# A change to a kernel

A Trainium2 kernel in raw Bass. Each change is traced through the code before it is run; then its result is given, and at the end why.

## The inputs

The reference program's inputs, by name, type and shape:

~~~text
x: float32 [16, 256, 512]
ctx_512: float32 [16, 256, 128]
L0_attn_Wq: float32 [3, 512, 512]
L0_attn_Wk: float32 [3, 512, 512]
L0_attn_Wv: float32 [3, 512, 512]
L0_attn_fc_w: float32 [512, 512]
L0_attn_fc_b: float32 [512]
L0_xattn_Wq: float32 [512, 512]
L0_xattn_Wkv_expand: float32 [1024, 128]
L0_xattn_Wout: float32 [512, 512]
L0_ffn_gate_w: float32 [64, 512]
L0_ffn_w_gate: float32 [64, 512, 352]
L0_ffn_w_up: float32 [64, 512, 352]
L0_ffn_w_down: float32 [64, 352, 512]
L0_ffn_sh_gate: float32 [704, 512]
L0_ffn_sh_up: float32 [704, 512]
L0_ffn_sh_down: float32 [512, 704]
~~~

## The kernel

This version passes the check below. Parts that the changes do not touch are left out, as marked.

~~~python
import math
from contextlib import ExitStack
import concourse.bass as bass
from concourse import mybir
F32 = mybir.dt.float32
F16 = mybir.dt.float16
U32 = mybir.dt.uint32
ALU = mybir.AluOpType
ACT = mybir.ActivationFunctionType
AX = mybir.AxisListType
P = 128
B, N, E = 16, 256, 512
T = B * N
H = 3
NH, HD, L = 16, 32, 128
NX, F, TOPK, CAP = 64, 352, 6, 128
FS = 2 * F
EC = E // P
NB = N // P
FC = 3
F_START = [0, P, F - P]
SC6 = 6
S_START = [0, P, 2 * P, 3 * P, 4 * P, FS - P]
EPS = 1e-5
W_SCALE = 64.0
SLOTS = NX * CAP
DUMMY = T
NO_SLOT = 16384.0
PASSES = [(0, 0), (0, 1), (1, 0)]
class Memory:
    def __init__(self, nc, stack):
        self.nc, self.stack = nc, stack
    def sb(self, name, shape, dt):
        return self.stack.enter_context(self.nc.sbuf_tensor(name, shape, dt))
    def ps(self, name, shape, dt):
        return self.stack.enter_context(self.nc.psum_tensor(name, shape, dt))
    def sem(self, name):
        return self.nc.alloc_semaphore(name)
def own_wait(eng, taken):
    eng.sem_inc(taken, 1)
def inverse_root(dve, link, out, variance, tmp):
    v, bits, t = tmp[:, 0], tmp[:, 1], tmp[:, 2]
    link(dve.tensor_scalar(v, variance, EPS, None, ALU.add))
    link(dve.tensor_scalar(bits.bitcast(U32), v.bitcast(U32), 1, None, ALU.logical_shift_right))
    link(dve.tensor_scalar(out.bitcast(U32), bits.bitcast(U32), -1.0, float(0x5F3759DF), ALU.mult, ALU.add))
    for _ in range(3):
        link(dve.tensor_tensor(t, out, out, ALU.mult))
        link(dve.scalar_tensor_tensor(t, t, -0.5, v, ALU.mult, ALU.mult))
        link(dve.scalar_tensor_tensor(out, t, 1.5, out, ALU.add, ALU.mult))
def build(nc, x, xT, ctxT, wq, wk, wv, fcT, fcb, xwqT, wkvT, woutT, gateT, w_gate, w_up, w_down,
          sgT, suT, sdT, out):
    x2_d = nc.dram_tensor("x2_rows", (T + CAP, E), F32).ap()
    x2T_d = nc.dram_tensor("x2_transposed", (T // P, P, 2 * EC * P), F16).ap()
    table_d = nc.dram_tensor("slot_table", (SLOTS, 2), U32).ap()
    moe_d = nc.dram_tensor("expert_sums", (T + CAP, E), F32).ap()
    with ExitStack() as outer:
# ... lines 57 to 64 left out
        with ExitStack() as s:
            mem = Memory(nc, s)
            w = dict(
                A=mem.sb("A_split", [P, 2, H, EC, E], F16),
                M=mem.sb("M_split", [P, 2, H, EC, E], F16),
# ... lines 70 to 86 left out
            with ExitStack() as t:
                attend(nc, Memory(nc, t), ident, w, z_cols, x, xT, ctxT, x2_d, x2T_d, table_d, moe_d)
        with ExitStack() as s:
            experts(nc, Memory(nc, s), ident, z, w_gate, w_up, w_down, x2_d, x2T_d, table_d, moe_d, stage,
                    sgT, suT, sdT)
        with ExitStack() as s:
            finish(nc, Memory(nc, s), moe_d, z, out)
def prepare(nc, mem, ident, w, z_cols, wq, wk, wv, fcT, fcb, xwqT, wkvT, woutT, gateT):
    NSTAGE = 4
# ... lines 96 to 105 left out
    def rows(a):
        return a.rearrange("(c p) n -> p c n", p=P)
# ... lines 108 to 117 left out
    def operands_split(kind, h):
        return 2 + 3 * h if kind == "M" else 4 + 3 * h
# ... lines 120 to 127 left out
    def at(n):
        src, dst, cols = items[n]
        st = stage[:, n % NSTAGE, 0:cols]
        return st.rearrange("p (c n) -> p c n", c=src.shape[1]), dst
    with nc.Block() as block:
        @block.sync
        def _(sp):
            for n in range(len(items)):
                if n >= NSTAGE:
                    sp.wait_ge(low, n - NSTAGE + 1)
                sp.dma_start(at(n)[0], items[n][0]).then_inc(staged[n % NSTAGE], 16)
            sp.dma_start(w["bias"][:, :], fcb.rearrange("(a n) -> a n", a=1).broadcast_to([P, E]))\
              .then_inc(bias_in, 16)
            sp.wait_ge(bias_in, 16)
# ... lines 142 to 145 left out
            def then_wait(ins):
                ins.then_inc(step, 1)
                done[0] += 1
                pool.wait_ge(step, done[0])
# ... lines 150 to 166 left out
            pool.iota(w["iota"][:, :], pattern=[[1, NX]], base=0, channel_multiplier=0,
                      allow_small_or_imprecise_dtypes=True).then_inc(const, 1)
            pool.iota(w["first"][:, :], pattern=[[CAP, NX]], base=0, channel_multiplier=0,
                      allow_small_or_imprecise_dtypes=True).then_inc(const, 1)
            pool.iota(w["token"][:, :], pattern=[[P, NB]], base=0, channel_multiplier=1,
                      allow_small_or_imprecise_dtypes=True).then_inc(const, 1)
            then_wait(pool.iota(empty_id[:, :], pattern=[[0, NX]], base=DUMMY, channel_multiplier=1,
                                allow_small_or_imprecise_dtypes=True))
            then_wait(pool.memset(w["empty"][:, :, :].bitcast(F32), 0.0))
            pool.tensor_copy(w["empty"][:, :, 0], empty_id[:, :]).then_inc(const, 1)
            pool.wait_ge(const, 9)
        @block.scalar
        def _(act):
            def split(n):
                act.wait_ge(staged[n % NSTAGE], 16 * (n // NSTAGE + 1))
                src, dst = at(n)
                act.activation(dst(0), src, ACT.Copy, scale=W_SCALE).then_inc(high, 1)
            n = 0
            for j, (kind, h, c) in enumerate(folds):
                while n < min(len(items), operands_split(kind, h) + (c + 1) // 2):
                    split(n)
                    n += 1
                act.wait_ge(folded, j + 1)
                act.activation(w[kind][:, 0, h, c, :], bank[j % 4][:, :], ACT.Copy,
                               scale=1.0 / W_SCALE ** 2).then_inc(fold_high, 1)
            while n < len(items):
                split(n)
                n += 1
            act.wait_ge(high, len(items))
            act.wait_ge(fold_high, len(folds))
        @block.vector
        def _(dve):
            def split(n):
                dve.wait_ge(high, n + 1)
                src, dst = at(n)
                dve.scalar_tensor_tensor(dst(1), src, W_SCALE, dst(0), ALU.mult, ALU.subtract)\
                   .then_inc(low, 1)
            n = 0
            for j, (kind, h, c) in enumerate(folds):
                while n < min(len(items), operands_split(kind, h) + (c + 1) // 2):
                    split(n)
                    n += 1
                dve.wait_ge(fold_high, j + 1)
                dve.scalar_tensor_tensor(w[kind][:, 1, h, c, :], bank[j % 4][:, :], 1.0 / W_SCALE ** 2,
                                         w[kind][:, 0, h, c, :], ALU.mult, ALU.subtract)\
                   .then_inc(fold_low, 1)
            while n < len(items):
                split(n)
                n += 1
            dve.wait_ge(low, len(items))
            dve.wait_ge(fold_low, len(folds))
        @block.tensor
        def _(pe):
            for j, (kind, h, c) in enumerate(folds):
                pe.wait_ge(low, operands_split(kind, h))
                if j >= 4:
                    pe.wait_ge(fold_low, j - 3)
                left = (vs if kind == "M" else qs)
                right = fs if kind == "M" else ks
                k = 0
                for d in range(EC):
                    for a, b in PASSES:
                        moving = right[:, b, d, :] if kind == "M" else right[:, b, h, d, :]
                        last = pe.matmul(bank[j % 4][:, :], left[:, a, h, d, c * P:(c + 1) * P], moving,
                                         start=(k == 0), stop=(k == 3 * EC - 1))
                        k += 1
                last.then_inc(folded, 1)
BODY = [
    ("Y", 0, 0), ("Y", 0, 1), ("V", 0, 0), ("V", 0, 1), ("T", 0, 0), ("T", 1, 0), ("K", 0, 0),
    ("K", 1, 0), ("TX", 0, 0), ("TX", 1, 0), ("Q", 0, 0), ("Q", 1, 0), ("R", 0, 0), ("C", 0, 0),
    ("C", 1, 0), ("CT", 0, 0), ("M", 0, 0), ("S", 0, 0), ("S", 0, 1), ("M", 1, 0), ("S1", 0, 0),
    ("Y", 1, 0), ("M", 2, 0), ("Y", 1, 1), ("M", 3, 0), ("V", 1, 0), ("S2", 0, 0), ("S", 1, 0),
    ("S", 1, 1), ("S1", 1, 0), ("V", 1, 1), ("MT", 0, 0), ("MT", 1, 0), ("RM", 0, 0), ("S2", 1, 0),
    ("Y", 2, 0), ("ST", 0, 0), ("Y", 2, 1), ("P", 0, 0), ("ST", 1, 0), ("RS", 0, 0), ("P", 1, 0),
    ("V", 2, 0), ("AV", 0, 0), ("ST", 2, 0), ("OM", 0, 0), ("S", 2, 0), ("S", 2, 1), ("S1", 2, 0),
    ("P", 2, 0), ("AV", 1, 0), ("ST", 3, 0), ("OM", 1, 0), ("V", 2, 1), ("S2", 2, 0), ("P", 3, 0),
    ("AV", 2, 0), ("OM", 2, 0), ("O", 0, 0), ("AV", 3, 0), ("OM", 3, 0), ("O", 1, 0), ("OUT", 0, 0),
    ("OUT", 1, 0), ("LN", 0, 0),
]
A_STEPS = {"Y", "V", "S", "S1", "S2", "O"}
X_READER = [s for s in BODY if s[0] in ("Y", "V", "S")][-1]
C_STEPS = {"TX", "R", "RM", "CT", "RS"}
RING_STEPS = {"Y", "V", "S", "O", "T", "Q", "K", "C", "MT", "AV", "OUT", "TX", "R", "CT"}
SPLIT_STEPS = {"Y", "V", "T", "Q", "K", "C", "TX"}
RING = 4
RING_A, RING_B, RING_C = 20, 16, 4
LINKS_A, LINKS_B, LINKS_C, LINKS_LN = 6, 4, 12, 14
def done_before(i, per_a, per_b=0, per_c=0):
    if isinstance(i, int):
        return per_a * min(i, B) + per_b * min(max(i - 1, 0), B) + per_c * min(max(i - 2, 0), B)
    return i * (per_a + per_b + per_c) - (per_b + 2 * per_c)
def attend(nc, mem, ident, w, spare, x, xT, ctxT, x2_d, x2T_d, table_d, moe_d):
    x_in = mem.sb("x_in", [P, NB, E], F32)
    xT_in = mem.sb("xT_in", [P, EC, N], F32)
    c_in = mem.sb("ctx_in", [P, N], F32)
    xb = mem.sb("x_plus_bias", [P, NB, E], F32)
    xs = mem.sb("xT_split", [P, 2, EC, N], F16)
    cs = mem.sb("ctx_split", [P, 2, N], F16)
    e32 = mem.sb("exp_scores", [P, NB, N], F32)
    ws = mem.sb("weights_split", [P, 2, H, NB, N], F16)
    srow = mem.sb("score_rows", [P, NB, 4], F32)
    pre = mem.sb("pre_norm", [P, NB, E], F32)
    stats = mem.sb("stats", [P, 2 * NB, 6], F32)
    mv = mem.sb("mean_var", [P, 2 * NB, 2], F32)
    rstd = mem.sb("rstd", [P, 2 * NB], F32)
    root_tmp = mem.sb("root_tmp", [P, 3, 2 * NB], F32)
    x1 = mem.sb("x1", [P, NB, E], F32)
    x1s = mem.sb("x1T_split", [P, 2, EC, N], F16)
    q = mem.sb("q_split", [P, 2, EC, N], F16)
    k = mem.sb("k_split", [P, 2, EC, N], F16)
    cv = mem.sb("cv_split", [P, 2, NB, E], F16)
    mx = mem.sb("maxima", [P, NB, P], F32)
    mT = mem.sb("maxima_T", [P, N], F16)
    at_col = [0]
    def spare_cols(n):
        at_col[0] += n
        return spare[:, at_col[0] - n:at_col[0]]
    p32 = spare_cols(2 * 4 * (N + P)).rearrange("p (s r n) -> p s r n", s=2, r=4)
    ps = spare_cols(2 * 4 * (N + P)).bitcast(F16).rearrange("p (s a r n) -> p s a r n", s=2, a=2, r=4)
    v = spare_cols(H * NB * E).bitcast(F16).rearrange("p (a h t n) -> p a h t n", a=2, h=H, t=NB)
    os_ = spare_cols(EC * N).bitcast(F16).rearrange("p (a c n) -> p a c n", a=2, c=EC)
    x2s = spare_cols(NB * EC * P).bitcast(F16).rearrange("p (t a c n) -> p t a c n", t=NB, a=2, c=EC)
    hot = spare_cols(NB * TOPK * NX).rearrange("p (t k n) -> p t k n", t=NB, k=TOPK)
    hit = spare_cols(NB * TOPK * NX).rearrange("p (t k n) -> p t k n", t=NB, k=TOPK)
    y = spare_cols(EC * N).bitcast(F16).rearrange("p (a c n) -> p a c n", a=2, c=EC)
    pre2 = spare_cols(NB * E).rearrange("p (t n) -> p t n", t=NB)
    x2 = spare_cols(NB * E).rearrange("p (t n) -> p t n", t=NB)
    rden = mem.sb("inv_denominator", [P, N], F32)
    o32 = mem.sb("cross_out", [P, 2, N], F32)
    lg = mem.sb("logits", [P, NB, NX], F32)
    ex = mem.sb("exp_logits", [P, NB, NX], F32)
    top = mem.sb("top8", [P, NB, 8], F32)
    topi = mem.sb("top8_index", [P, NB, 8], U32)
    topf = mem.sb("top8_index_float", [P, NB, 8], F32)
    etop = mem.sb("exp_top8", [P, NB, 8], F32)
    rrow = mem.sb("router_rows", [P, NB, 4], F32)
    chosen = mem.sb("chosen", [P, NB, NX], F16)
    total = mem.sb("chosen_before", [P, NX], F16)
    over = mem.sb("over_capacity", [P, NB, NX], F32)
    slot = mem.sb("slots", [P, NB, NX], F32)
    slotk = mem.sb("slot_of_choice", [P, NB, TOPK], F32)
    sloti = mem.sb("slot_of_choice_int", [P, NB, TOPK], U32)
    rec = mem.sb("table_records", [P, NB, TOPK, 2], U32)
    bank = [mem.ps(f"ring{n}", [P, 512], F32) for n in range(RING)]
    quad = mem.ps("quad", [P, 4, 512], F32)
    xT_loaded, ctx_loaded, x_loaded = mem.sem("xT_loaded"), mem.sem("ctx_loaded"), mem.sem("x_loaded")
# ... lines 313 to 315 left out
    free = mem.sem("ring_free")
    smax = mem.sem("score_max")
    sexp = mem.sem("score_exp")
    whigh = mem.sem("attention_weight_high")
    wready = mem.sem("attention_weights_ready")
# ... lines 321 to 332 left out
    chosen_ready = mem.sem("chosen_ready")
    rec_ready = mem.sem("records_ready")
    scattered = mem.sem("records_scattered")
    rec_used = mem.sem("records_used")
    dve_step = mem.sem("dve_step")
    xfer = mem.sem("pool_high_half")
    taken = mem.sem("waits_taken")
    FULL = lambda steps: {s: n for n, s in enumerate(x for x in steps if x[0] in RING_STEPS)}
    SPLIT = lambda steps: {s: n for n, s in enumerate(x for x in steps if x[0] in SPLIT_STEPS)}
    class Body:
        def __init__(self, i):
            self.i = i
            self.a = not (isinstance(i, int) and i >= B)
            self.b = not (isinstance(i, int) and not 1 <= i <= B)
            self.c = not (isinstance(i, int) and i < 2)
            self.steps = [s for s in BODY if
                          (self.a if s[0] in A_STEPS else self.c if s[0] in C_STEPS else
                           self.a or self.b if s[0] == "LN" else self.b)]
            self.ring, self.split = FULL(self.steps), SPLIT(self.steps)
        def is_(self, i):
            return isinstance(self.i, int) and self.i == i
        def job(self, *step):
            return done_before(self.i, RING_A, RING_B, RING_C) + (self.ring[step] + 1)
        def last_job(self, *step):
            steps = [s for s in BODY if s in FULL(BODY) and (s[0] in A_STEPS or not self.is_(1))]
            after = len(steps) - 1 - steps.index(step)
            return done_before(self.i, RING_A, RING_B, RING_C) - after
        def high(self, *step):
            return done_before(self.i, 12, 8, 2) + (self.split[step] + 1)
        def n(self, per_a, per_b, per_c, extra):
            return done_before(self.i, per_a, per_b, per_c) + extra
        def bank(self, *step):
            return bank[self.ring[step] % RING]
        def reuse(self, eng, *step):
            j = self.ring[step]
            if not (self.is_(0) and j < RING):
                eng.wait_ge(free, done_before(self.i, RING_A, RING_B, RING_C) + (j - RING + 1))
    def bodies(eng, emit):
        emit(Body(0))
        emit(Body(1))
        with eng.Fori(2, B) as i:
            emit(Body(i))
        emit(Body(B))
        emit(Body(B + 1))
    x_d = x.rearrange("(t p) e -> p t e", p=P)
    xT_d = xT.rearrange("(c p) t -> p c t", p=P)
    with nc.Block() as block:
        @block.sync
        def _(sp):
            def fills():
                sp.dma_start(table_d.rearrange("(e p) c -> p e c", p=CAP), w["empty"][:, :, :])\
                  .then_inc(slots_empty, 16)
                n = 0
                for r in range(0, T, 2 * P):
                    sp.dma_start(moe_d[r:r + 2 * P, :].rearrange("(p r) n -> p (r n)", r=2), w["zeros"][:, :])\
                      .then_inc(filled, 16)
                    n += 1
                for d in (moe_d, x2_d):
                    sp.dma_start(d[T:T + CAP, :], w["zeros"][:, 0:E]).then_inc(filled, 16)
                    n += 1
                return n
            filling = [0]
            def emit(b):
                i = b.i
                if b.a:
                    if not b.is_(0):
                        sp.wait_ge(xT_split, b.n(1, 0, 0, 0))
                    sp.dma_start(xT_in[:, :, :], xT_d[:, :, bass.ds(i * N, N)]).then_inc(xT_loaded, 16)
                if b.b:
                    if not b.is_(1):
                        sp.wait_ge(ctx_split_, b.n(0, 1, 0, 0))
                    sp.dma_start(c_in[:, :], ctxT[:, bass.ds((i - 1) * N, N)]).then_inc(ctx_loaded, 16)
                if b.a:
                    if not b.is_(0):
                        sp.wait_ge(xb_ready, b.n(1, 0, 0, 0))
                    sp.dma_start(x_in[:, :, :], x_d[:, bass.ds(i * NB, NB), :]).then_inc(x_loaded, 16)
                if b.c:
                    sp.wait_ge(ln2, b.n(0, 0, 1, 1))
                    sp.dma_start(x2_d[bass.ds((i - 2) * N, N), :].rearrange("(t p) e -> p t e", p=P),
                                 x2[:, :, :]).then_inc(x2_stored, 16)
                    sp.wait_ge(free, b.job("TX", 1, 0))
                    sp.dma_start(x2T_d[bass.ds((i - 2) * NB, NB), :, :].rearrange("t p n -> p t n"),
                                 x2s[:, :, :, :, :].rearrange("p t a c n -> p t (a c n)"))\
                      .then_inc(x2T_stored, 16)
                if b.is_(0):
                    filling[0] = fills()
            sp.sem_inc(x2_stored, 1)
            sp.sem_inc(x2T_stored, 1)
            bodies(sp, emit)
            sp.wait_ge(x2_stored, 16 * B + 1)
            sp.wait_ge(x2T_stored, 16 * B + 1)
            sp.wait_ge(filled, 16 * filling[0])
        @block.gpsimd
        def _(pool):
            def emit(b):
                if b.a:
                    pool.wait_ge(xT_loaded, b.n(16, 0, 0, 16))
                    if not b.is_(0):
                        pool.wait_ge(full, b.last_job(*X_READER))
                    own_wait(pool, taken)
                    pool.tensor_copy(xs[:, 0, :, :], xT_in[:, :, :]).then_inc(xfer, 1)
                    pool.wait_ge(xfer, b.n(1, 1, 0, 1))
                    pool.tensor_tensor(xs[:, 1, :, :], xT_in[:, :, :], xs[:, 0, :, :], ALU.subtract)\
                        .then_inc(xT_split, 1)
                if b.b:
                    pool.wait_ge(ctx_loaded, b.n(0, 16, 0, 16))
                    if not b.is_(1):
                        pool.wait_ge(full, b.last_job("C", 1, 0))
                    own_wait(pool, taken)
                    pool.tensor_copy(cs[:, 0, :], c_in[:, :]).then_inc(xfer, 1)
                    pool.wait_ge(xfer, b.n(1, 1, 0, 2 if b.a else 1))
                    pool.tensor_tensor(cs[:, 1, :], c_in[:, :], cs[:, 0, :], ALU.subtract)\
                        .then_inc(ctx_split_, 1)
                if b.a:
                    pool.wait_ge(x_loaded, b.n(16, 0, 0, 16))
                    if not b.is_(0):
                        pool.wait_ge(ln1, b.n(1, 0, 0, 0))
                    for t in range(NB):
                        last = pool.tensor_tensor(xb[:, t, :], x_in[:, t, :], w["bias"][:, :], ALU.add)
                    last.then_inc(xb_ready, 1)
                if b.b:
                    for g in range(EC):
                        pool.wait_ge(pexp, b.n(0, 4, 0, g + 1))
                        own_wait(pool, taken)
                        pool.affine_select(
                            out=p32[:, g % 2, :, 0:2 * P], in_=p32[:, g % 2, :, 0:2 * P],
                            compare_op=ALU.is_ge, fill=0.0, base=0, pattern=[[0, 4], [0, 2], [1, P]],
                            channel_multiplier=-1).then_inc(pmask, 1)
                if b.c:
                    pool.wait_ge(rec_ready, b.n(0, 0, 1, 1))
                    own_wait(pool, taken)
                    for tb in range(NB):
                        for c in range(TOPK):
                            pool.indirect_dma_start(
                                table_d, bass.IndirectOffsetOnAxis(ap=sloti[:, tb, c:c + 1], axis=0),
                                rec[:, tb, c, :], None, bounds_check=SLOTS - 1, oob_is_err=False)\
                                .then_inc(scattered, 16)
                if b.is_(0):
                    pool.wait_ge(slots_empty, 16)
                    pool.sem_inc(rec_used, 1)
                if b.c:
                    pool.wait_ge(scattered, 16 * NB * TOPK * b.n(0, 0, 1, 1))
                    pool.sem_inc(rec_used, 1)
            bodies(pool, emit)
            pool.wait_ge(scattered, 16 * NB * TOPK * B)
        @block.tensor
        def _(pe):
            def product(out_, left, right, chunks, inc=None):
                n = 0
                for c in range(chunks):
                    for a, b in PASSES:
                        last = pe.matmul(out_, left(a, c), right(b, c), start=(n == 0),
                                         stop=(n == 3 * chunks - 1))
                        n += 1
                return last
            def emit(b):
                for s in b.steps:
                    name, g, h = s
                    if s in b.ring:
                        b.reuse(pe, *s)
                        o = b.bank(*s)
                    if name == "Y":
                        if h == 0 and g == 0:
                            pe.wait_ge(xT_split, b.n(1, 0, 0, 1))
                        for l in range(2):
                            f = 2 * h + l
                            last = product(o[:, l * N:(l + 1) * N],
                                           lambda a, c: w["A"][:, a, g, c, f * P:(f + 1) * P],
                                           lambda a, c: xs[:, a, c, :], EC)
                    elif name == "V":
                        last = product(o[:, :], lambda a, c: xs[:, a, c, h * P:(h + 1) * P],
                                       lambda a, c: w["M"][:, a, g, c, :], EC)
                    elif name == "S":
                        pe.wait_ge(free, b.job("Y", g, 1))
                        last = product(o[:, 0:N], lambda a, c: xs[:, a, c, h * P:(h + 1) * P],
                                       lambda a, c: y[:, a, c, :], EC)
                    elif name == "O":
                        pe.wait_ge(free, b.job("V", H - 1, 1))
                        pe.wait_ge(wready, b.n(H, 0, 0, H))
                        last = product(o[:, :],
                                       lambda a, c: ws[:, a, c // NB, c % NB, g * P:(g + 1) * P],
                                       lambda a, c: v[:, a, c // NB, c % NB, :], H * NB)
                    elif name in ("T", "TX"):
                        src = x1 if name == "T" else x2
                        pe.wait_ge(ln1 if name == "T" else ln2, b.n(0, 1, 0, 1) if name == "T" else b.n(0, 0, 1, 1))
                        for l in range(2):
                            for t in range(NB):
                                last = pe.transpose(o[:, (l * NB + t) * P:(l * NB + t + 1) * P],
                                                    src[:, t, (2 * g + l) * P:(2 * g + l + 1) * P],
                                                    ident[:, :])
                    elif name == "Q":
                        pe.wait_ge(free, b.job("T", 1, 0))
                        for l in range(2):
                            d = 2 * g + l
                            last = product(o[:, l * N:(l + 1) * N],
                                           lambda a, c: w["xwq"][:, a, c, d * P:(d + 1) * P],
                                           lambda a, c: x1s[:, a, c, :], EC)
                    elif name == "K":
                        if g == 0:
                            pe.wait_ge(ctx_split_, b.n(0, 1, 0, 1))
                        for l in range(2):
                            d = 2 * g + l
                            last = product(o[:, l * N:(l + 1) * N],
                                           lambda a, c: w["wkv"][:, a, d * P:(d + 1) * P],
                                           lambda a, c: cs[:, a, :], 1)
                    elif name == "C":
                        last = product(o[:, :], lambda a, c: cs[:, a, g * P:(g + 1) * P],
                                       lambda a, c: w["wkv"][:, a, E:2 * E], 1)
                    elif name == "M":
# ... lines 542 to 553 left out
                        last.then_inc(quad_full, 1)
                    elif name == "MT":
                        pe.wait_ge(quad_max, b.n(0, 4, 0, 4))
                        last = pe.transpose(o[:, 0:P], mx[:, g, :], ident[:, :])
                    elif name == "ST":
                        if g == 0:
                            pe.wait_ge(free, b.job("MT", 1, 0))
                        else:
                            pe.wait_ge(pexp, b.n(0, 4, 0, g))
                        for lo, hi, k0, q0 in ((0, P, P, P), (P, P + N, 0, 0)):
                            for n, (a, c) in enumerate(PASSES):
                                for r in range(4):
                                    rows = slice(32 * r, 32 * r + 32)
                                    pe.matmul(quad[:, r, lo:hi], k[rows, a, g, k0:k0 + P],
                                              q[rows, c, g, q0:N], start=(n == 0), stop=False)
                            for r in range(4):
                                rows = slice(32 * r, 32 * r + 32)
                                last = pe.matmul(quad[:, r, lo:hi], w["pick"][rows, g, :],
                                                 mT[rows, q0:N], start=False, stop=True)
                        last.then_inc(quad_full, 1)
                    elif name == "AV":
                        pe.wait_ge(pready, b.n(0, 4, 0, g + 1))
                        if g == 0:
# ... lines 577 to 601 left out
                    elif name == "R":
                        pe.wait_ge(free, b.job("TX", 1, 0))
                        for t in range(NB):
                            last = product(o[:, t * NX:(t + 1) * NX],
                                           lambda a, c: x2s[:, t, a, c, :],
                                           lambda a, c: w["gate"][:, a, c, :], EC)
                    elif name == "CT":
                        pe.wait_ge(chosen_ready, b.n(0, 0, 1, 1))
                        pe.matmul(o[:, 0:NX], w["before"][:, :], chosen[:, 0, :], start=True, stop=False)
                        pe.matmul(o[:, 0:NX], w["ones"][:, :], total[:, :], start=False, stop=True)
                        pe.matmul(o[:, NX:2 * NX], w["before"][:, :], chosen[:, 1, :], start=True, stop=False)
                        pe.matmul(o[:, NX:2 * NX], w["ones"][:, :], total[:, :], start=False, stop=False)
                        last = pe.matmul(o[:, NX:2 * NX], w["ones"][:, :], chosen[:, 0, :], start=False, stop=True)
                    if s in b.ring:
                        last.then_inc(full, 1)
# ... lines 617 to 633 left out
        SC = 1.0 / math.sqrt(E)
        @block.scalar
        def _(act):
            def emit(b):
                for s in b.steps:
# ... lines 639 to 645 left out
                    elif name == "S":
# ... lines 647 to 649 left out
                        act.activation(e32[:, h, :], b.bank(*s)[:, 0:N], ACT.Exp, scale=SC,
                                       bias=srow[:, h, 1:2], accum_out=srow[:, h, 2:3]).then_inc(sexp, 1)
                    elif name == "S1":
                        for t in range(NB):
                            act.wait_ge(free, b.job("S", g, t))
                            act.activation(ws[:, 0, g, t, :], e32[:, t, :], ACT.Copy,
                                           scale=srow[:, t, 3:4]).then_inc(whigh, 1)
                    elif name == "ST":
                        act.wait_ge(quad_full, b.n(0, 8, 0, 4 + g + 1))
                        if not (b.is_(1) and g < 2):
                            act.wait_ge(pready, b.n(0, 4, 0, g - 1))
                        act.activation(p32[:, g % 2, :, :], quad[:, :, 0:N + P], ACT.Exp).then_inc(pexp, 1)
                    elif name == "P":
                        act.wait_ge(pmask, b.n(0, 4, 0, g + 1))
                        if g >= 2:
                            act.wait_ge(full, b.job("AV", g - 2, 0))
                        act.activation(ps[:, g % 2, 0, :, :], p32[:, g % 2, :, :], ACT.Copy).then_inc(phigh, 1)
                    elif name == "OM":
                        act.wait_ge(free, b.job("AV", g, 0))
                        act.activation(os_[:, 0, g, :], o32[:, g % 2, :], ACT.Copy).then_inc(ohigh, 1)
                    elif name == "RM":
                        act.wait_ge(rmax, b.n(0, 0, 1, 1))
                        for t in range(NB):
# ... lines 673 to 678 left out
        def _(dve):
# ... lines 680 to 683 left out
            def emit(b):
                links[0] = 0
                def link(ins):
                    ins.then_inc(dve_step, 1)
                    links[0] += 1
                    dve.wait_ge(dve_step, done_before(b.i, LINKS_A, LINKS_B, LINKS_C) + b.i * LINKS_LN + (1 + links[0]))
                def norm(parts):
# ... lines 691 to 693 left out
                    link(last)
                    own_wait(dve, taken)
                    for n, _, _ in rows:
                        last = dve.bn_aggr(mv[:, n, :], stats[:, n, :])
# ... lines 698 to 704 left out
                for s in b.steps:
                    name, g, h = s
                    o = b.bank(*s) if s in b.ring else None
                    if s in b.split:
                        dve.wait_ge(high, b.high(*s))
# ... lines 710 to 718 left out
                    elif name == "S":
                        dve.wait_ge(full, b.job(*s))
                        link(dve.reduce_max(srow[:, h, 0:1], o[:, 0:N], axis=AX.X))
                        dve.tensor_scalar(srow[:, h, 1:2], srow[:, h, 0:1], -SC, None, ALU.mult)\
                           .then_inc(smax, 1)
                    elif name == "S1":
                        for t in range(NB):
                            dve.wait_ge(sexp, b.n(2 * H, 0, 0, 2 * g + t + 1))
                            dve.reciprocal(srow[:, t, 3:4], srow[:, t, 2:3]).then_inc(free, 1)
                    elif name == "S2":
                        dve.wait_ge(whigh, b.n(2 * H, 0, 0, 2 * g + 2))
                        for t in range(NB):
# ... lines 731 to 749 left out
                    elif name == "M":
                        dve.wait_ge(quad_full, b.n(0, 8, 0, g + 1))
                        own_wait(dve, taken)
                        for qb, lo, n in ((0, 0, P), (1, P, N)):
                            for r in range(4):
# ... lines 755 to 758 left out
                        last.then_inc(quad_max, 1)
                    elif name == "MT":
                        dve.wait_ge(full, b.job(*s))
                        dve.tensor_copy(mT[:, g * P:(g + 1) * P], o[:, 0:P]).then_inc(free, 1)
                    elif name == "P":
                        dve.wait_ge(phigh, b.n(0, 4, 0, g + 1))
                        dve.tensor_tensor(ps[:, g % 2, 1, :, :], p32[:, g % 2, :, :], ps[:, g % 2, 0, :, :],
                                          ALU.subtract).then_inc(pready, 1)
                    elif name == "AV":
                        dve.wait_ge(full, b.job(*s))
                        link(dve.reciprocal(rden[:, :], o[:, N:2 * N]))
                        dve.tensor_tensor(o32[:, g % 2, :], o[:, 0:N], rden[:, :], ALU.mult)\
                           .then_inc(free, 1)
                    elif name == "OM":
                        dve.wait_ge(ohigh, b.n(0, 4, 0, g + 1))
                        dve.tensor_tensor(os_[:, 1, g, :], o32[:, g % 2, :], os_[:, 0, g, :], ALU.subtract)\
# ... lines 775 to 779 left out
                    elif name == "R":
# ... lines 781 to 783 left out
                        dve.wait_ge(free, b.job(*s))
                        own_wait(dve, taken)
                        for t in range(NB):
                            last = dve.max(top[:, t, :], lg[:, t, :])
                        link(last)
                        dve.tensor_scalar(rrow[:, :, 0:1], top[:, :, 0:1], -1.0 / W_SCALE, None, ALU.mult)\
                           .then_inc(rmax, 1)
                        for t in range(NB):
# ... lines 792 to 794 left out
                        for t in range(NB):
                            last = dve.tensor_tensor(
                                hot[:, t, :, :], w["iota"][:, :].unsqueeze(1).to_broadcast([P, TOPK, NX]),
                                topf[:, t, 0:TOPK].unsqueeze(2).to_broadcast([P, TOPK, NX]), ALU.is_equal)
                        link(last)
                        for t in range(NB):
                            with nc.allow_low_precision(reason="the sum is 0 or 1"):
                                last = dve.tensor_reduce(
                                    chosen[:, t, :], hot[:, t, :, :].rearrange("p k e -> p e k"),
                                    axis=AX.X, op=ALU.add)
                        last.then_inc(chosen_ready, 1)
                    elif name == "RM":
                        dve.wait_ge(rec_used, b.n(0, 0, 1, 1))
                        dve.wait_ge(rexp, b.n(0, 0, 2 * NB, 2 * NB))
                        link(dve.reciprocal(rrow[:, :, 2:3], rrow[:, :, 1:2]))
                        for t in range(NB):
                            dve.tensor_scalar(rec[:, t, :, 1].bitcast(F32), etop[:, t, 0:TOPK], rrow[:, t, 2:3],
                                              1.0 / W_SCALE, ALU.mult, ALU.mult)
                            last = dve.tensor_copy(rec[:, t, :, 0], w["token"][:, t:t + 1].to_broadcast([P, TOPK]))
                        link(last)
                        link(dve.tensor_scalar(w["token"][:, :], w["token"][:, :], float(N), None, ALU.add))
                    elif name == "CT":
                        dve.wait_ge(full, b.job(*s))
                        count = o[:, 0:NB * NX].rearrange("p (t n) -> p t n", t=NB)
# ... lines 819 to 823 left out
                        link(dve.tensor_tensor(total[:, :], total[:, :], chosen[:, 1, :], ALU.add))
                    elif name == "RS":
                        dve.wait_ge(free, b.job("CT", 0, 0))
                        link(dve.tensor_tensor(slot[:, :, :], slot[:, :, :], over[:, :, :], ALU.add))
                        for t in range(NB):
                            last = dve.tensor_tensor(hit[:, t, :, :], hot[:, t, :, :],
                                                     slot[:, t, :].unsqueeze(1).to_broadcast([P, TOPK, NX]),
                                                     ALU.mult)
                        link(last)
                        link(dve.tensor_reduce(slotk[:, :, :], hit[:, :, :, :], axis=AX.X, op=ALU.add))
                        dve.tensor_copy(sloti[:, :, :], slotk[:, :, :]).then_inc(rec_ready, 1)
                assert links[0] == LINKS_A * b.a + LINKS_B * b.b + LINKS_C * b.c + LINKS_LN * (b.a or b.b)
            bodies(dve, emit)
MOE = [
# ... lines 838 to 841 left out
MOE_JOBS = {s: n for n, s in enumerate(x for x in MOE if not x[0].startswith("W"))}
MOE_BANK = [n % 8 for n in range(16)] + [3]
MOE_SPLITS = [s for s in MOE if s[0] in ("X", "HT", "SHT")]
MOE_GATES = [s for s in MOE if s[0] in ("G", "SG")]
MOE_UPS = [s for s in MOE if s[0] in ("U", "SU")]
MOE_WEIGHTS = [s for s in MOE if s[0].startswith("W")]
def experts(nc, mem, ident, z, w_gate, w_up, w_down, x2_d, x2T_d, table_d, moe_d, shared_stage,
            sgT, suT, sdT):
    BODIES = T // P
    NJ = len(MOE_JOBS)
    HALF = FS // 2
    assert NX == 2 * BODIES and HALF <= 512 and len(MOE_BANK) == NJ
    shared = dict(SG=mem.sb("shared_gate", [P, 2, EC, FS], F16), SU=mem.sb("shared_up", [P, 2, EC, FS], F16),
                  SD=mem.sb("shared_down", [P, 2, SC6, E], F16))
    wf = dict(WG=mem.sb("gate_in", [P, 2, EC * F], F32), WU=mem.sb("up_in", [P, 2, EC * F], F32),
              WD=mem.sb("down_in", [P, 2, FC * E], F32))
    wh = dict(WG=mem.sb("w_gate_split", [P, 2, 2, EC * F], F16), WU=mem.sb("w_up_split", [P, 2, 2, EC * F], F16),
              WD=mem.sb("w_down_split", [P, 2, 2, FC * E], F16))
# ... lines 860 to 887 left out
    added = mem.sem("expert_added")
    taken = mem.sem("waits_taken_3")
    def count(order, i, step):
        return i * len(order) + (order.index(step) + 1)
    def job(i, *step):
        return i * NJ + (MOE_JOBS[step] + 1)
    def bank_of(step):
        return banks[MOE_BANK[MOE_JOBS[step]]]
    def reuse(eng, i, step, first):
        j = MOE_JOBS[step]
        earlier = [n for n in range(j) if MOE_BANK[n] == MOE_BANK[j]]
        if earlier:
            eng.wait_ge(free, i * NJ + (earlier[-1] + 1))
        elif not first:
            before = max(n for n in range(NJ) if MOE_BANK[n] == MOE_BANK[j])
            eng.wait_ge(free, i * NJ + (before + 1 - NJ))
    def bodies(eng, emit):
        emit(0, True)
        with eng.Fori(1, BODIES) as i:
            emit(i, False)
    with nc.Block() as block:
        @block.sync
        def _(sp):
            sp.dma_start(records[:, :, :], table_d.rearrange("(e p) c -> p e c", p=CAP)).then_inc(records_in, 16)
            def emit(i, first):
                if first:
# ... lines 914 to 916 left out
                for s in range(2):
# ... lines 918 to 924 left out
                    for k, a in (("WG", w_gate), ("WU", w_up)):
                        if not first:
                            sp.wait_ge(w_low, count(MOE_WEIGHTS, i - 1, (k, s)))
                        sp.dma_start(wf[k][:, s, :],
                                     a[bass.ds(e, 1), :, :].rearrange("o (p c) f -> p (o c f)", c=EC))\
                          .then_inc(w_in[k, s], 16)
                    if s == 0:
                        if not first:
                            sp.wait_ge(full, job(i - 1, "SU", 1))
                        sp.dma_start(x2t[:, :, :, :].rearrange("p a c n -> p (a c n)"),
                                     x2T_d[bass.ds(i, 1), :, :].rearrange("o p n -> p (o n)")).then_inc(x2t_in, 16)
                    if first:
                        sp.wait_ge(zero_rows, 1)
# ... lines 938 to 940 left out
                    sp.dma_start(down[:, 0:FC - 1, :],
                                 w_down[bass.ds(e, 1), 0:(FC - 1) * P, :].rearrange("o (c p) n -> p (o c) n", p=P))\
                      .then_inc(w_in["WD", s], 16)
                    sp.dma_start(down[FC * P - F:P, FC - 1, :],
                                 w_down[bass.ds(e, 1), (FC - 1) * P:F, :].rearrange("o p n -> p (o n)"))\
                      .then_inc(w_in["WD", s], 16)
                if not first:
                    sp.wait_ge(free, job(i - 1, "SD", 0))
                sp.dma_start(x2n[:, :], x2_d[bass.ds(i * P, P), :]).then_inc(x2n_in, 16)
            bodies(sp, emit)
        @block.gpsimd
        def _(pool):
            def gather(i, first):
                for s in range(2):
                    if not first:
                        pool.wait_ge(gathered[s], 16 * i)
                        pool.wait_ge(full, job(i - 1, "X", s))
                        own_wait(pool, taken)
                    pool.tensor_copy(gi[:, s, :], records[:, bass.ds(2 * i + s, 1), 0]).then_inc(index_ready, 1)
                    pool.wait_ge(index_ready, (4 * i - 2 if not first else 0) + (s + 1))
                    own_wait(pool, taken)
                    pool.indirect_dma_start(xg[:, s, :], None, x2_d,
                                            bass.IndirectOffsetOnAxis(ap=gi[:, s, :], axis=0),
                                            bounds_check=T + CAP - 1).then_inc(gathered[s], 16)
            def add(i, first, gathers_after):
                for s in range(2):
                    pool.wait_ge(free, job(i, "D", s))
                    if not (first and s == 0):
                        pool.wait_ge(added, 32 * i + 16 * s)
                    own_wait(pool, taken)
                    pool.tensor_copy(si[:, s, :], records[:, bass.ds(2 * i + s, 1), 0]).then_inc(index_ready, 1)
                    pool.wait_ge(index_ready, 4 * i + (2 + gathers_after + s + 1))
                    own_wait(pool, taken)
                    pool.indirect_dma_start(moe_d, bass.IndirectOffsetOnAxis(ap=si[:, s, :], axis=0),
                                            d32[:, s, :], None, bounds_check=T + CAP - 1,
                                            compute_op=ALU.add).then_inc(added, 16)
            pool.wait_ge(records_in, 16)
            gather(0, True)
            gather(1, False)
            add(0, True, 2)
            with pool.Fori(2, BODIES) as i:
                gather(i, False)
                add(i - 1, False, 2)
            add(BODIES - 1, False, 0)
            pool.wait_ge(added, 32 * BODIES)
        @block.tensor
        def _(pe):
            def product(out_, left, right, chunks):
                n = 0
                for c in range(chunks):
                    for a, b in PASSES:
                        last = pe.matmul(out_, left(a, c), right(b, c), start=(n == 0),
                                         stop=(n == 3 * chunks - 1))
                        n += 1
                return last
# ... lines 996 to 1044 left out
        def halves(step):
            name, s = step
            if name == "X":
                return EC * P, lambda a: xgs[:, s, a, :, :].rearrange("p c n -> p (c n)")
            if name == "HT":
                return FC * P, lambda a: hs[:, s, a, :, :].rearrange("p f n -> p (f n)")
            return FC * P, lambda a: shs[:, a, FC * s:FC * (s + 1), :].rearrange("p f n -> p (f n)")
        def silu_of(name, s):
            return silu32[:, s, :] if name in ("G", "U") else ssilu32[:, s * HALF:(s + 1) * HALF]
        @block.scalar
        def _(act):
            def split_shared(name):
                act.activation(shared[name][:, 0, :, :].rearrange("p c n -> p (c n)"),
                               shared_stage[name], ACT.Copy, scale=W_SCALE).then_inc(shared_high, 1)
# ... lines 1059 to 1088 left out
        def _(dve):
# ... lines 1090 to 1093 left out
            def split_shared(n, name):
                dve.wait_ge(shared_high, n + 1)
                dve.scalar_tensor_tensor(shared[name][:, 1, :, :].rearrange("p c n -> p (c n)"),
                                         shared_stage[name], W_SCALE,
                                         shared[name][:, 0, :, :].rearrange("p c n -> p (c n)"),
                                         ALU.mult, ALU.subtract).then_inc(shared_low, 1)
            split_shared(0, "SG")
            dve.wait_ge(records_in, 16)
            def emit(i, first):
                for step in MOE:
# ... lines 1104 to 1128 left out
                    elif name == "D":
# ... lines 1130 to 1132 left out
                        dve.tensor_scalar(d32[:, s, :], bank_of(step)[:, :],
                                          records[:, bass.ds(2 * i + s, 1), 1].bitcast(F32), None, ALU.mult)\
                           .then_inc(free, 1)
                    elif name == "SD":
                        dve.wait_ge(full, job(i, *step))
                        dve.wait_ge(x2n_in, 16 * i + 16)
                        dve.scalar_tensor_tensor(z[:, bass.ds(i, 1), :].rearrange("p o n -> p (o n)"),
                                                 bank_of(step)[:, :], 1.0 / W_SCALE, x2n[:, :],
                                                 ALU.mult, ALU.add).then_inc(free, 1)
            bodies(dve, emit)
def finish(nc, mem, moe_d, z, out):
    R = 4
    TILES = T // (P * R)
# ... lines 1146 to 1156 left out
    def rows(d, n):
        return d[n * P * R:(n + 1) * P * R, :].rearrange("(r p) n -> p r n", r=R)
    with nc.Block() as block:
        @block.sync
        def _(sp):
            for n in range(TILES):
                if n >= 2:
                    sp.wait_ge(summed, n - 1)
                sp.dma_start(a[:, n % 2], rows(moe_d, n)).then_inc(loaded[n % 2], 16)
# ... lines 1166 to 1168 left out
            def link(ins):
                ins.then_inc(step, 1)
                links[0] += 1
                dve.wait_ge(step, links[0])
# ... lines 1173 to 1204 left out
def kernel(x, ctx_512, L0_attn_Wq, L0_attn_Wk, L0_attn_Wv, L0_attn_fc_w, L0_attn_fc_b, L0_xattn_Wq,
# ... lines 1206 to 1210 left out
    def rows(a):
        return np.ascontiguousarray(a)
# ... lines 1213 to 1222 left out
    }
    nc = bacc.Bacc("TRN2", target_bir_lowering=False, num_devices=1)
    args = [nc.dram_tensor(f"in_{k}", a.shape, mybir.dt.from_np(a.dtype), kind="ExternalInput").ap()
            for k, a in arrays.items()]
    out = nc.dram_tensor("out_rows_dram", (T, E), F32, kind="ExternalOutput").ap()
# ... lines 1228 to 1231 left out
~~~

## The check

Each version is built for the chip and then run in the instruction-level simulator with its race detector on. The run must end, and the outputs must be finite and agree with the reference within bounds. A version can fail by a data race, a semaphore race, a deadlock, NaN or inf, wrong values, a read of memory that it has not written, or a refusal by the build. The simulator fills memory that was never written with NaN and refuses most reads of bytes that still belong to an earlier tile.

## Change 1, to the kernel above

~~~diff
--- before.py
+++ after.py
@@ -234,12 +234,12 @@
 BODY = [
     ("Y", 0, 0), ("Y", 0, 1), ("V", 0, 0), ("V", 0, 1), ("T", 0, 0), ("T", 1, 0), ("K", 0, 0),
     ("K", 1, 0), ("TX", 0, 0), ("TX", 1, 0), ("Q", 0, 0), ("Q", 1, 0), ("R", 0, 0), ("C", 0, 0),
-    ("C", 1, 0), ("CT", 0, 0), ("M", 0, 0), ("S", 0, 0), ("S", 0, 1), ("M", 1, 0), ("S1", 0, 0),
+    ("C", 1, 0), ("M", 0, 0), ("S", 0, 0), ("S", 0, 1), ("S1", 0, 0), ("M", 1, 0), ("CT", 0, 0),
     ("Y", 1, 0), ("M", 2, 0), ("Y", 1, 1), ("M", 3, 0), ("V", 1, 0), ("S2", 0, 0), ("S", 1, 0),
-    ("S", 1, 1), ("S1", 1, 0), ("V", 1, 1), ("MT", 0, 0), ("MT", 1, 0), ("RM", 0, 0), ("S2", 1, 0),
-    ("Y", 2, 0), ("ST", 0, 0), ("Y", 2, 1), ("P", 0, 0), ("ST", 1, 0), ("RS", 0, 0), ("P", 1, 0),
+    ("S", 1, 1), ("S1", 1, 0), ("V", 1, 1), ("MT", 0, 0), ("MT", 1, 0), ("RM", 0, 0), ("RS", 0, 0),
+    ("Y", 2, 0), ("ST", 0, 0), ("S2", 1, 0), ("Y", 2, 1), ("P", 0, 0), ("ST", 1, 0), ("P", 1, 0),
     ("V", 2, 0), ("AV", 0, 0), ("ST", 2, 0), ("OM", 0, 0), ("S", 2, 0), ("S", 2, 1), ("S1", 2, 0),
-    ("P", 2, 0), ("AV", 1, 0), ("ST", 3, 0), ("OM", 1, 0), ("V", 2, 1), ("S2", 2, 0), ("P", 3, 0),
+    ("P", 2, 0), ("S2", 2, 0), ("AV", 1, 0), ("ST", 3, 0), ("V", 2, 1), ("OM", 1, 0), ("P", 3, 0),
     ("AV", 2, 0), ("OM", 2, 0), ("O", 0, 0), ("AV", 3, 0), ("OM", 3, 0), ("O", 1, 0), ("OUT", 0, 0),
     ("OUT", 1, 0), ("LN", 0, 0),
 ]
@@ -450,6 +450,15 @@
                     for t in range(NB):
                         last = pool.tensor_tensor(xb[:, t, :], x_in[:, t, :], w["bias"][:, :], ALU.add)
                     last.then_inc(xb_ready, 1)
+                def scatter(first, end):
+                    if first == 0:
+                        pool.wait_ge(rec_ready, b.n(0, 0, 1, 1))
+                        own_wait(pool, taken)
+                    for tb, c in [(tb, c) for tb in range(NB) for c in range(TOPK)][first:end]:
+                        pool.indirect_dma_start(
+                            table_d, bass.IndirectOffsetOnAxis(ap=sloti[:, tb, c:c + 1], axis=0),
+                            rec[:, tb, c, :], None, bounds_check=SLOTS - 1, oob_is_err=False)\
+                            .then_inc(scattered, 16)
                 if b.b:
                     for g in range(EC):
                         pool.wait_ge(pexp, b.n(0, 4, 0, g + 1))
@@ -458,15 +467,10 @@
                             out=p32[:, g % 2, :, 0:2 * P], in_=p32[:, g % 2, :, 0:2 * P],
                             compare_op=ALU.is_ge, fill=0.0, base=0, pattern=[[0, 4], [0, 2], [1, P]],
                             channel_multiplier=-1).then_inc(pmask, 1)
-                if b.c:
-                    pool.wait_ge(rec_ready, b.n(0, 0, 1, 1))
-                    own_wait(pool, taken)
-                    for tb in range(NB):
-                        for c in range(TOPK):
-                            pool.indirect_dma_start(
-                                table_d, bass.IndirectOffsetOnAxis(ap=sloti[:, tb, c:c + 1], axis=0),
-                                rec[:, tb, c, :], None, bounds_check=SLOTS - 1, oob_is_err=False)\
-                                .then_inc(scattered, 16)
+                        if b.c:
+                            scatter(g * NB * TOPK // EC, (g + 1) * NB * TOPK // EC)
+                elif b.c:
+                    scatter(0, NB * TOPK)
                 if b.is_(0):
                     pool.wait_ge(slots_empty, 16)
                     pool.sem_inc(rec_used, 1)
~~~

### Trace

1. The diff, hunk by hunk.
 - BODY: CT moves behind ("S",0,0), ("S",0,1), S1(0) and M(1). S1(0) now precedes M(1).
 - BODY: RS moves from behind ST(1) to right after RM. S2(1) moves behind ST(0).
 - BODY: S2(2) moves ahead of AV(1). OM(1) moves behind ("V",2,1). Ring banks and the `full`/`free` counts follow this order.
 - Pool: a nested `scatter(first, end)` holds the rec_ready wait and the indirect DMAs.
 - Pool: the 12 DMAs are issued in chunks inside the `for g in range(EC)` loop, or in one go under `elif b.c`. This touches sloti, rec, table_d and `scattered`.

2. Ring numbering of a full body. Y(0) is 0,1, V(0) 2,3, T 4,5, K 6,7, TX 8,9, Q 10,11, R 12, C 13,14, S(0) 15,16, CT 17, Y(1) 18,19, V(1,0) 20, S(1) 21,22, V(1,1) 23, MT 24,25. Then Y(2) 26,27, V(2,0) 28, AV0 29, S(2) 30,31, AV1 32, V(2,1) 33, AV2 34, O0 35, AV3 36, O1 37, OUT 38,39. That makes 40 = 20+16+4. The total and the SPLIT order are unchanged.

3. Is `free` still raised in ring order? S banks are released not in S but in S1, by `dve.reciprocal(...).then_inc(free, 1)`. Any ring step between S and its S1 on VectorE would take the wrong count. S(0) is now followed directly by S1, and CT comes after it, so the release order is 15, 16, 17. S(1) and S(2) also have only their S1 next. Had CT gone between S and S1, the counts would have broken; it did not.

4. Bank reuse at the new places. S(0,0), j=15, waits for `free` 12 of this body. CT, j=17, waits for 14, with bank 17%4=1 last held by C(0,0), number 13. Y(1,1), j=19, needs 16, so S(0,0) is released, which S1(0) does earlier on VectorE. All of these lie earlier in every engine's list.

5. Edge bodies. Body 0 has only A steps and Body 1 has A and B, so neither has CT, and their ring lists keep their order. Body B+1 has TX, TX, R, CT, RM, RS in the same order as before.
 X_READER is still ("V",2,1). `last_job` for it counts AV2, O0, AV3, O1, OUT, OUT behind it, which is 6, and no CT.
 `last_job("C",1,0)` counts CT although Body 1 had none, so at i=2 its wait is one too low. Does that let the pool overwrite cs early? The pool first waited in the same body for `full` at V(2,1) of Body 1, and the tensor queue puts that matmul after C(1,0). In body B, which lacks the A wait, the predecessor is a full body and the count is exact.

6. CT operands. CT reads chosen and total after `pe.wait_ge(chosen_ready, ...)`. VectorE updates total only behind `dve.wait_ge(full, b.job(*s))` in CT, and the next R overwrites chosen later still. Its two groups in one bank run one after the other, so the second `start=True` clears bits of a finished group; the data stays, as the Trainium skill says of PSUM's bits. RS waits `free` for CT, which is earlier in the list. The CT lines 819-823 are left out, but their order towards R, RM and RS remains R, CT, RM, RS.

7. Circular waits around S1(0), M(1) and CT. TensorE: M0, S, S, M1, CT. VectorE: M0, S, S, S1, M1, CT. ScalarE's S produces sexp from smax, VectorE's S1 takes sexp, and ScalarE's S1 takes `free`. None of these needs M1 or CT. TensorE's CT needs chosen_ready from R, further back. No cycle.

8. S2 moves. S2(1) waits `whigh` 2g+2=4, raised by ScalarE S1(1) much earlier. It still precedes S(2,0), the next writer of e32, and S1(2), the next writer of srow column 3. S2(2) waits whigh 6, raised by ScalarE S1(2), ahead of P(2) there. Its wready serves O0, later. S2 has no link in the printed lines, and totals per body do not depend on order. ScalarE's waits for S (647-649) are partly left out; the order S2(g) before S(g+1) is preserved, so a wait on wready there would be met.

9. OM(1) behind V(2,1). o32 slot 1 is rewritten by AV(3), still after OM(1) on VectorE. ScalarE's V(2,1) needs that matmul, which follows ST(3) on TensorE; ST(3) waits pexp 3 from ST(2). V(2,1), j=33, needs `free` 30, through AV0. ScalarE ST(3) waits pready 2, from P(1). Everything needed lies earlier.

10. Scatter chunks. NB*TOPK=12, EC=4: g=0 gives 0:3, g=1 3:6, g=2 6:9, g=3 9:12, so twelve DMAs exactly once. Body 0 and 1 have `b.c` false, Body B takes the loop, and Body B+1 takes `elif` with 0:12. The wait and own_wait sit under `first == 0`, met once per body. Chunks 1 to 3 follow on the same pool stream, so they inherit the rec_ready wait.

11. Does the wait between affine_select calls stall the attention chain? After pmask for g=0 the pool waits for rec_ready from RS. RS now precedes P(0) on VectorE and depends on RM (rec_used, rexp) and CT. rec_used comes from the pool's previous body: body 2 needs 1, given in Body 0; body 3 needs 2, given at the end of body 2. rexp comes from ScalarE's RM, which stands before ST(0). None waits for a current pmask. The pool then answers pexp 2, and ScalarE's P(1) can go on. In the old order RS stood behind P(0) and ST(1), which would also have been reachable, since only pmask 1 is needed for P(0).

12. Lifetimes of rec and sloti. All twelve DMAs read them until `scattered` reaches 192 per body, then `rec_used` rises. RM waits rec_used before writing rec, and RS writes sloti after RM on the same engine. Moving RS closer to RM keeps that guard. The last `link` in RM also closes its rec writes before rec_ready. Both waits on `scattered` are still for whole 192-multiples with every DMA of the body issued, so no partial count is trusted.

13. New neighbours on VectorE. RM ends with a link and RS opens with a wait and a link. RS ends on sloti, and the next ring step Y(2,0) shares nothing with it. P(2) then S2(2) use p32/ps against e32/ws. M1 then CT use mx/quad against a ring bank. On the pool, affine_select touches p32 and the DMA reads sloti and rec: disjoint. Operand expressions and allocations are unchanged.

14. Weighing. The riskiest access is the early scatter reading sloti and rec between the masks; `pool.wait_ge(rec_ready, ...)` at g=0, together with RS ahead of P(0), closes it. The `free` order for CT is closed by S1(0) standing ahead of it. Some doubt remains over the left-out norm, S2 and CT lines. The forecast is a pass.

Verdict before the run: it passes the check (chance of passing: 90 in 100).

### Result

The version passed the check.

## Why change 1 passed

A near version failed with a data race:

~~~text
RaceCondition: Single-core race (core 0)
READ(exp_scores) without proper synchronization with prior op WRITE(exp_scores) which is Activation instruction #121, but this READ is only synchronized with Activation instructions through #120.
Prior Instruction I-3878 : ACT Activation wait:S[attention_weights_ready]>=R[Activation_tmp_3875] out=[dt.float32@exp_scores_set:[[512, 128], [1, 256]], dt.float32@score_rows_set+2:[[8, 128], [1, 1]]] in=[dt.float32@ring3_set:[[512, 128], [1, 256]], dt.float32@score_rows_set+1:[[8, 128], [1, 1]], 0.044194173824159216, 0] func=ActivationFunctionType.Exp  update:S[score_exp]++1
[cut]
~~~

From that version to this one:

~~~diff
--- before.py
+++ after.py
@@ -235,10 +235,10 @@
     ("Y", 0, 0), ("Y", 0, 1), ("V", 0, 0), ("V", 0, 1), ("T", 0, 0), ("T", 1, 0), ("K", 0, 0),
     ("K", 1, 0), ("TX", 0, 0), ("TX", 1, 0), ("Q", 0, 0), ("Q", 1, 0), ("R", 0, 0), ("C", 0, 0),
-    ("C", 1, 0), ("M", 0, 0), ("S", 0, 0), ("S", 0, 1), ("M", 1, 0), ("CT", 0, 0), ("S1", 0, 0),
+    ("C", 1, 0), ("M", 0, 0), ("S", 0, 0), ("S", 0, 1), ("S1", 0, 0), ("M", 1, 0), ("CT", 0, 0),
     ("Y", 1, 0), ("M", 2, 0), ("Y", 1, 1), ("M", 3, 0), ("V", 1, 0), ("S2", 0, 0), ("S", 1, 0),
     ("S", 1, 1), ("S1", 1, 0), ("V", 1, 1), ("MT", 0, 0), ("MT", 1, 0), ("RM", 0, 0), ("RS", 0, 0),
     ("Y", 2, 0), ("ST", 0, 0), ("S2", 1, 0), ("Y", 2, 1), ("P", 0, 0), ("ST", 1, 0), ("P", 1, 0),
     ("V", 2, 0), ("AV", 0, 0), ("ST", 2, 0), ("OM", 0, 0), ("S", 2, 0), ("S", 2, 1), ("S1", 2, 0),
-    ("P", 2, 0), ("AV", 1, 0), ("ST", 3, 0), ("OM", 1, 0), ("V", 2, 1), ("S2", 2, 0), ("P", 3, 0),
+    ("P", 2, 0), ("S2", 2, 0), ("AV", 1, 0), ("ST", 3, 0), ("V", 2, 1), ("OM", 1, 0), ("P", 3, 0),
     ("AV", 2, 0), ("OM", 2, 0), ("O", 0, 0), ("AV", 3, 0), ("OM", 3, 0), ("O", 1, 0), ("OUT", 0, 0),
     ("OUT", 1, 0), ("LN", 0, 0),
~~~

The riskiest place is the count on `free`. S releases its bank not in S but in S1, through `dve.reciprocal(srow[:, t, 3:4], srow[:, t, 2:3]).then_inc(free, 1)`, while `job` numbers ring steps in BODY order. So no other ring step may release on VectorE between S and its S1. This rule comes from the code.

With ring index 15 and 16 for S(0) and 17 for CT, their jobs are 16, 17 and 18. This version lists `("S", 0, 1), ("S1", 0, 0), ("M", 1, 0), ("CT", 0, 0)`, so VectorE raises `free` in that order. M is no ring step.

The near version had CT between S and S1. CT's release then made the count 16, which ScalarE's S1 waits for at t=0. VectorE had not yet waited on `sexp`, so nothing ordered the Exp write before the read. The message fits: the write is to `exp_scores`, from `ring3` (15 % 4 = 3), into `score_rows_set+2`, which is S(0,0). The message does not name the reader; likely it is S1's Copy of `e32[:, 0, :]`.

The chunked scatter holds because its one `rec_ready` wait precedes every chunk on the same engine, RS comes before P(1), the first step that needs a mask issued behind that wait, and `rec_used` follows all twelve DMAs. The earlier passing kernel had CT before S and only M(1) between S and S1.

On a chip. No chip run of this version is shown, and a pass in the simulator leaves that open.

The trace in hindsight. Step 3 decided it and named the near version's fault in advance: "Had CT gone between S and S1, the counts would have broken". Steps 10 to 12 close the scatter: chunks 0:3, 3:6, 6:9 and 9:12, then `scattered` at 16 × 12 = 192 per body.

One step is false. Step 5 says "Body 0 has only A steps"; `self.a or self.b if s[0] == "LN"` gives Body 0 LN as well. LN is not a ring step, so the conclusion stands. Its count for C(1,0) at i=2 is right: the wait is 31, the job 32.

Steps 6 and 8 rested partly on left-out CT, S2 and S lines. The near run's message shows S's Exp waiting on `attention_weights_ready`, and the pass settles the remaining doubt for the simulator only.

To carry over. When steps of a static order list are moved and one step's release of a counted semaphore is issued by a later step, check that no other step releases on that semaphore between the two.
